# A change to a kernel

A Trainium2 kernel in raw Bass. Each change is traced through the code before it is run; then its result is given, and at the end why.

## The inputs

From the reference program:

~~~python
kernel_name = 'mk_sandwich_d1_jaxref_r4_4d6cee'
~~~

The reference program's inputs, by name, type and shape:

~~~text
L0_attn_x: float32 [8, 512, 256]
L0_attn_norm_w: float32 [256]
L0_attn_norm_b: float32 [256]
L0_attn_in_w: float32 [1024, 256]
L0_attn_in_b: float32 [1024]
L0_attn_conv_w: float32 [512, 1, 4]
L0_attn_conv_b: float32 [512]
L0_attn_xproj_w: float32 [33, 512]
L0_attn_A_log: float32 [16]
L0_attn_D: float32 [512]
L0_attn_out_w: float32 [256, 512]
L0_attn_out_b: float32 [256]
L0_ffn_n1_w: float32 [256]
L0_ffn_n2_w: float32 [256]
L0_ffn_wq: float32 [256, 256]
L0_ffn_wk: float32 [256, 256]
L0_ffn_wv: float32 [256, 256]
L0_ffn_wo: float32 [256, 256]
L0_ffn_qn_w: float32 [16]
L0_ffn_kn_w: float32 [16]
L0_ffn_gate_w: float32 [4, 256]
L0_ffn_e0_up: float32 [512, 256]
L0_ffn_e0_down: float32 [256, 512]
L0_ffn_e1_w1: float32 [512, 256]
L0_ffn_e1_w2: float32 [512, 256]
L0_ffn_e1_down: float32 [256, 512]
L0_ffn_e2_l1: float32 [512, 256]
L0_ffn_e2_l2: float32 [512, 512]
L0_ffn_e2_l3: float32 [512, 512]
L0_ffn_e2_l4: float32 [256, 512]
L0_ffn_e3_down: float32 [256, 256]
L0_ffn_e3_up: float32 [512, 256]
L0_ffn_e3_out: float32 [256, 512]
~~~

## The kernel

This version passes the check below. Parts that the changes do not touch are left out, as marked.

~~~python
from contextlib import ExitStack
import concourse.bass as bass
from concourse import mybir
F32 = mybir.dt.float32
F32R = mybir.dt.float32r
BF16 = mybir.dt.bfloat16
U32 = mybir.dt.uint32
I32 = mybir.dt.int32
ACT = mybir.ActivationFunctionType
ALU = mybir.AluOpType
AX = mybir.AxisListType
P = 128
EPS_LN = 1e-5
EPS_RMS = 1.1920929e-07
MASKED = -1e30
class Links:
    def __init__(self, eng, sem, per):
        self.eng, self.sem, self.per, self.base, self.k = eng, sem, per, 0, 0
    def batch(self, b):
        assert self.k in (0, self.per), (self.k, self.per)
        self.base, self.k = b * self.per, 0
    def __call__(self, ins):
        self.k += 1
        ins.then_inc(self.sem, 1)
        self.eng.wait_ge(self.sem, self.base + self.k)
# ... lines 26 to 69 left out
def alone(eng, passed):
    eng.sem_inc(passed, 1)
# ... lines 72 to 75 left out
def mixer_attention_experts(nc, d, scratch, out):
    B, T, D = d["x"].shape
    NT = T // P
# ... lines 79 to 81 left out
    HD = 16
# ... lines 83 to 86 left out
    ZM = 64
# ... lines 88 to 95 left out
    with ExitStack() as ctx:
        def sem(name):
            return ctx.enter_context(nc.semaphore(name))
# ... lines 99 to 101 left out
        with ExitStack() as first:
            def sb(name, shape, dt=F32):
                return first.enter_context(nc.sbuf_tensor(name, shape, dt))
# ... lines 105 to 118 left out
            for name, n in (("norm_w", KC), ("norm_b", KC), ("in_b", 2 * IC), ("conv_w", 4 * IC),
                            ("conv_b", IC), ("D", IC), ("n1_w", KC), ("qn_w", 1), ("kn_w", 1)):
                at[name] = vecs[:, col:col + n]
                col += n
            b_in = sb("b_in", [P, 2 * IC])
            d2 = sb("d2", [P, IC])
            out_b = sb("out_b", [P, D])
            x = sb("x_sb", [P, NT, D])
            u = sb("u", [P, NT, D])
            z = sb("z", [P, NT, D])
            zT_h, zT_l = sb("zT_h", [P, KC, T], F32R), sb("zT_l", [P, KC, T], F32R)
            xi = sb("xi", [P, IC, T + 3])
            xc = sb("xc", [P, IC, T])
# ... lines 132 to 142 stand in the diff
            ms, rqk, nt = (sb(n, [P, NT * 2 * H]) for n in ("ms", "rqk", "nt"))
            qkT = sb("qkT", [P, 2, 2, T], F32R)
            v2 = sb("v2", [P, NT, D])
            v = sb("v", [P, NT, H, 32])
            qS, kS = sb("qS", [P, SLOTS, 2, T], F32R), sb("kS", [P, SLOTS, 2, T], F32R)
            mxs = sb("mxs", [P, 2, 8])
            nm = sb("nm", [P, 2, 16], F32R)
            nmT = sb("nmT", [16, 2, P], F32R)
            pt = sb("pt", [P, PTS, T])
            oTs = sb("oTs", [P, T])
            rc = sb("rc", [P, NT, 4])
            otok = sb("otok", [P, NT, D])
            oT = sb("oT", [P, KC, T])
            w_stage = pt[:, 0:8, :].rearrange("p s t -> p (s t)")
            win_f = w_stage[:, 0:KC * 2 * DI].rearrange("p (k n) -> p k n", k=KC)
# ... lines 158 to 168 stand in the diff
            def in_order(table):
                return [f"{name}{i}" for slot in range(NPAIR * UNITS) for name in table for i in due(table, name, slot)]
            f_order, o_order = in_order(FRONT), in_order(ODD)
            fb = Banks(banks[0:3], [sem(f"front_full{i}") for i in range(3)],
                       [sem(f"front_moved{i}") for i in range(3)], f_order)
            ob = Banks(banks[3:4], [sem("o_full")], [sem("o_moved")], o_order)
            mx_bank, st_bank = banks[4:6], banks[6:8]
            mx_full, mx_read = sem("mx_full"), sem("mx_read")
            st_full, exp_done = sem("st_full"), sem("exp_done")
            w_loaded, consts, w_hi, bias_mm, w_ready = (
                sem(n) for n in ("w_loaded", "consts", "w_hi", "bias_mm", "w_ready"))
            x_loaded, x1_stored, xin_stored = sem("x_loaded"), sem("x1_stored"), sem("xin_stored")
# ... lines 181 to 186 stand in the diff
            v_placed = sem("v_placed")
            stacked = [sem(f"stacked{i}") for i in range(SLOTS)]
            nm_ready = sem("nm_ready")
            rows = [sem("rows0"), sem("rows1")]
            o_sums, res_loaded, xr_stored = sem("o_sums"), sem("res_loaded"), sem("xr_stored")
            dve_mix, dve_qk, dve_pre = sem("dve_mix"), sem("dve_qk"), sem("dve_pre")
            pool_mix, pool_pre = sem("pool_mix"), sem("pool_pre")
            pool_x, pool_u, dve_x = sem("pool_x"), sem("pool_u"), sem("dve_x")
            passed = sem("passed")
            def units(descending):
                w = (lambda i: (i + 1) * P) if descending else (lambda j: (NT - j) * P)
                full, three, two, one = (3, 2, 1, 0) if descending else (0, 1, 2, 3)
                res = []
# ... lines 200 to 225 left out
            def has_next(b):
                return not isinstance(b, int) or b < B - 1
            def is_first(b):
                return isinstance(b, int) and b == 0
            with nc.Block() as block:
                @block.sync
                def _(sp):
                    for dst, src in ((win_f, d["in_w"]), (wqkv_f, d["wqkv"]), (wout[:], d["out_w"]),
                                     (wo[:], d["wo"]), (wc, d["xproj_w"][:, :, 1 + HD:1 + 2 * HD]),
                                     (vecs[:], d["vecs"]), (out_b[:], d["out_b"])):
                        sp.dma_start(dst, src).then_inc(w_loaded, 16)
                    def store_qk(t, b):
                        for c in range(4):
                            fb.wait_moved(sp, t, f"qt{c}")
                            alone(sp, passed)
                            for part in range(2):
                                if c < 2:
                                    dst = q_dram[one(b), :, part, :, c, :].rearrange("b r d t -> (b r) d t")
                                else:
                                    dst = k_dram[one(b), :, :, part, c - 2, :].rearrange("b r d t -> (b r) d t")
                                sp.dma_start(dst, qkT[:, c % 2, part, :].bitcast(F32)).then_inc(qk_out[c % 2], 16)
                    def stack(b, pair):
                        s = pair % SLOTS
                        if pair == 0:
                            sp.wait_ge(qk_out[0], 64 * b + 64)
                            sp.wait_ge(qk_out[1], 64 * b + 64)
                            alone(sp, passed)
                        if pair >= SLOTS or not is_first(b):
                            sp.wait_ge(st_full, b * PU + (pair - SLOTS + 1) * UNITS)
                            alone(sp, passed)
# ... lines 256 to 263 left out
                    def load_residual(t, b):
                        ob.wait_full(sp, t, "t-1")
                        alone(sp, passed)
                        sp.wait_ge(xin_stored, 16 * (b + 1))
                        alone(sp, passed)
                        sp.dma_start(otok[:], of_batch(xr_dram, b)).then_inc(res_loaded, 16)
                    def store_xr(t, b):
                        ob.wait_moved(sp, t, "wo-1")
                        alone(sp, passed)
# ... lines 273 to 291 left out
                def _(pool):
                    nc.gpsimd.memset(ident[:], 0.0)
                    nc.gpsimd.memset(mask_q[:], 0.0)
                    nc.gpsimd.memset(mask_k[:], 0.0)
                    nc.gpsimd.memset(minus_half[:], -0.5)
                    nc.gpsimd.memset(v[:], 1.0)
                    nc.gpsimd.memset(xi[:], 0.0).then_inc(pool_pre, 1)
                    pool.wait_ge(pool_pre, 1)
                    nc.gpsimd.affine_select(out=ident[:], in_=ident[:], compare_op=ALU.not_equal, fill=1.0,
                                            base=0, pattern=[[-1, P]], channel_multiplier=1)
                    nc.gpsimd.affine_select(out=mask_q[:], in_=mask_q[:], compare_op=ALU.is_ge, fill=MASKED,
                                            base=0, pattern=[[-1, P]], channel_multiplier=1)
                    nc.gpsimd.affine_select(out=mask_k[:], in_=mask_k[:], compare_op=ALU.is_ge, fill=MASKED,
# ... lines 305 to 314 stand in the diff
                        link(tt(t, var, r0, ALU.mult))
                        link(tt(e, t, r0, ALU.mult))
# ... lines 317 to 323 stand in the diff
                                      op0=ALU.subtract, op1=ALU.mult)
                        return last
                    def load_x(b):
                        if not is_first(b):
                            pool.wait_ge(x1_ready, b)
                            alone(pool, passed)
                        pool.dma_start(x[:], of_batch(x_dram, b)).then_inc(x_loaded, 16)
# ... lines 331 to 337 stand in the diff
                            alone(pool, passed)
                        ulink.batch(b)
                        ulink(normed(u, x, mv, 0))
                        for i in range(NT):
                            last = tt(u[:, i, :], u[:, i, :], out_b[:], ALU.add)
                        last.then_inc(ub_ready, 1)
                    def place_v(t, b, tail):
                        fb.wait_moved(pool, t - 1, "v3")
                        fb.wait_moved(pool, t - 1, "v2")
                        fb.wait_moved(pool, t - 1, "v1")
                        if tail is not None:
                            ob.wait_full(pool, t, "pv-0")
                        alone(pool, passed)
                        for i in range(NT):
                            last = nc.gpsimd.tensor_copy(v[:, i, :, 0:HD], v2[:, i, :].rearrange("p (h d) -> p h d", d=HD))
                        last.then_inc(v_placed, 1)
                    def turn(t, tail, att, nxt, qkv, mix):
                        if is_first(mix):
                            load_x(mix)
                            xlink.batch(mix)
                            scales_of_x(mix)
                        if mix is not None:
                            make_u(mix)
                        if att is not None:
                            place_v(t, att, tail)
                        if mix is not None:
                            b = mix
                            link.batch(b)
                            pool.wait_ge(silu_done, b + 1)
                            for c in range(IC):
                                last = tt(sz[:, c, :], sz[:, c, :], xc[:, c, :], ALU.mult)
                            last.then_inc(p_ready, 1)
# ... lines 370 to 381 stand in the diff
                            normed(xin, u, mv1, 3).then_inc(xin_ready, 1)
                            pool.dma_start(of_batch(x1_dram, b), u[:]).then_inc(x1_stored, 16)
                            pool.wait_ge(xin_ready, b + 1)
                            alone(pool, passed)
                            pool.dma_start(of_batch(xr_dram, b), xin).then_inc(xin_stored, 16)
                    all_turns(pool, turn)
                    pool.wait_ge(x1_stored, 16 * B)
                    pool.wait_ge(xin_stored, 16 * B)
                @block.scalar
                def _(act):
                    activation, copy = nc.scalar.activation, ACT.Copy
                    for s in fb.moved + ob.moved:
                        act.sem_inc(s, 1)
                    act.sem_inc(exp_done, 2)
                    act.wait_ge(w_loaded, 16 * 7)
                    activation(win_h[:], win_f, copy)
                    activation(wqkv_h[:], wqkv_f, copy).then_inc(w_hi, 1)
                    act.wait_ge(w_ready, 1)
# ... lines 400 to 405 stand in the diff
                        fb.now_moved(activation(dst, bank[:], ACT.Identity, bias=b_in[:, m:m + 1]), f"in{m}")
                    def silus(t, b):
                        act.wait_ge(conv_done, b + 1)
                        for m in range(3):
                            fb.wait_moved(act, t, f"in{2 * IC - 1 - m}")
                        activation(sz[:], sz[:], ACT.Silu)
                        activation(xc[:], xc[:], ACT.Silu).then_inc(silu_done, 1)
                    def gate(t):
                        bank = fb.wait_full(act, t, "gate0")
                        fb.now_moved(activation(th[:], bank[:], ACT.Tanh, scale=0.5), "gate0")
                    def raw_and_squares(t, b, i):
                        bank = fb.wait_full(act, t, f"qk{i}")
# ... lines 418 to 420 left out
                    def qk_transposed(t, b, c):
                        if c >= 2 or not is_first(b):
                            act.wait_ge(qk_out[c % 2], b * 64 + (c // 2) * 32)
                        move_hi(t, f"qt{c}", qkT[:, c % 2, 0, :], at["qn_w"] if c < 2 else at["kn_w"], qk_hi)
                    def values(t, b, i):
                        bank = fb.wait_full(act, t, f"v{i}")
                        if i == 0 and not is_first(b):
                            act.wait_ge(v_placed, b)
                        fb.now_moved(activation(v2[:, i, :], bank[:, 0:D], copy), f"v{i}")
                    def minus_max(t, b, pair, slot_pair):
                        bank = ob.wait_full(act, t, f"mt{slot_pair - 1}")
                        if pair >= 2 or not is_first(b):
                            act.wait_ge(rows[pair % 2], b * (NPAIR * 8) + (pair // 2) * 16)
                        ob.now_moved(activation(nmT[:, pair % 2, :], bank[0:16, 0:P], copy), f"mt{slot_pair - 1}")
                    def exps(b, pair, n):
                        k = pair * UNITS + n
                        act.wait_ge(st_full, b * PU + k + 1)
                        activation(pt[:, k % PTS, :], st_bank[k % 2][:], ACT.Exp).then_inc(exp_done, 1)
                    def o_move(t, use, dst):
# ... lines 440 to 445 stand in the diff
                                exps(att, p, n)
                            if tail is not None:
                                if due(ODD, "pv-", slot):
                                    o_move(t, "pv-0", oTs[:])
                                for c in due(ODD, "t-", slot):
                                    o_move(t, f"t-{c}", oT[:, c, :])
                            if att is not None:
                                for g in due(ODD, "pv", slot):
                                    o_move(t, f"pv{g}", oTs[:])
                            if n == MT and of_pair(att, nxt, p + 1) is not None:
                                minus_max(t, *of_pair(att, nxt, p + 1), p + 1)
                            if mix is not None:
                                for c in due(FRONT, "zt", slot):
                                    move_hi(t, f"zt{c}", zT_h[:, c, :], at["norm_w"][:, c:c + 1], z_hi)
                                for m in due(FRONT, "in", slot):
                                    in_proj(t, m)
                            if qkv is not None:
                                for c in due(FRONT, "ht", slot):
# ... lines 464 to 469 stand in the diff
                                for i in due(FRONT, "qk", slot):
                                    raw_and_squares(t, qkv, i)
                            if qkv is not None:
                                for i in due(FRONT, "v", slot):
                                    values(t, qkv, i)
                                for c in due(FRONT, "qt", slot):
                                    qk_transposed(t, qkv, c)
# ... lines 477 to 483 stand in the diff
                    dve.sem_inc(sq_summed, 2)
                    nc.vector.memset(qS[:].bitcast(F32), 0.0)
                    nc.vector.memset(kS[0:SR].bitcast(F32), 0.0)
                    nc.vector.memset(kS[SR:P].bitcast(F32), 1.0)
                    dve.wait_ge(w_loaded, 16 * 7)
                    ts(wout[:], wout[:], 0.5, None, op0=ALU.mult)
                    ts(d2[:], at["D"], 2.0, 1.0, op0=ALU.mult, op1=ALU.add)
                    ts(at["qn_w"], at["qn_w"], float(HD) ** -0.5, None, op0=ALU.mult)
                    nc.vector.tensor_reduce(gate_col[:], wc, AX.X, ALU.add).then_inc(dve_pre, 1)
                    dve.wait_ge(dve_pre, 1)
                    for c in range(IC):
                        ts(wgate[:, c, :], gate_col[:, c:c + 1].to_broadcast([P, P]), 1.0 / HD, None, op0=ALU.mult)
                    dve.wait_ge(w_hi, 1)
                    tt(win_l[:], win_f, win_h[:].bitcast(F32), ALU.subtract)
# ... lines 498 to 523 stand in the diff
                        fb.now_moved(stt(dst, bank[:], w, hi.bitcast(F32), ALU.mult, ALU.subtract), use)
                    def conv(t, b, step):
                        if step == 0 and not is_first(b):
                            dve.wait_ge(xin_stored, 16 * b)
                        j = step % 4
                        for m in range(2 * (step // 4), 2 * (step // 4) + 2):
                            w = at["conv_w"][:, 4 * m + j:4 * m + j + 1]
                            if j == 0:
                                fb.wait_moved(dve, t, f"in{m}")
                                last = ts(xc[:, m, :], xi[:, m, 0:T], w, at["conv_b"][:, m:m + 1], op0=ALU.mult, op1=ALU.add)
                            else:
                                last = stt(xc[:, m, :], xi[:, m, j:j + T], w, xc[:, m, :], ALU.mult, ALU.add)
                        if step < 7:
                            link(last)
                        else:
                            last.then_inc(conv_done, 1)
                    def y(t, b):
                        fb.wait_moved(dve, t, "gate0")
                        dve.wait_ge(p_ready, b + 1)
                        for c in range(IC):
                            last = stt(sz[:, c, :], th[:], d2[:, c:c + 1], sz[:, c, :], ALU.add, ALU.mult)
                        last.then_inc(y_ready, 1)
                    def mixer_out(t, b, k):
                        dve.wait_ge(ub_ready, b + 1)
                        bank = fb.wait_full(dve, t, f"out{k}")
                        fb.now_moved(tt(z[:, 2 * k:2 * k + 2, :], bank[:].rearrange("p (i d) -> p i d", d=D),
                                        u[:, 2 * k:2 * k + 2, :], ALU.add), f"out{k}")
# ... lines 551 to 570 stand in the diff
                                                AX.X, ALU.add).then_inc(sq_summed, 1)
                    def guess_rsqrt(b):
                        dve.wait_ge(sq_summed, b * NT + NT + 2)
                        qlink(ts(ms[:], ms[:], 1.0 / HD, EPS_RMS, op0=ALU.mult, op1=ALU.add))
                        qlink(ts(rqk[:].bitcast(I32), ms[:].bitcast(I32), -0.5, float(0x5f3759df), op0=ALU.mult, op1=ALU.add))
                    def newton(b, step):
                        qlink(tt(nt[:], rqk[:], rqk[:], ALU.mult))
                        qlink(stt(nt[:], nt[:], -0.5, ms[:], ALU.mult, ALU.mult))
                        qlink(stt(rqk[:], nt[:], 1.5, rqk[:], ALU.add, ALU.mult))
                    def scale_qk():
                        for i in range(NT):
                            a = qk_raw[:, i, :].rearrange("p (h d) -> p h d", d=HD)
                            last = tt(a, a, rqk[:, i * 2 * H:(i + 1) * 2 * H].unsqueeze(2).to_broadcast([P, 2 * H, HD]), ALU.mult)
# ... lines 584 to 595 left out
                    def minus_max(b, pair):
                        k, m = b * NPAIR + pair, mxs[:, pair % 2, :]
                        dve.wait_ge(mx_read, b * PU + (pair + 1) * UNITS + 2)
                        ts(nm[:, pair % 2, 0:8], m, -1.0, None, op0=ALU.mult).then_inc(nm_ready, 1)
                        dve.wait_ge(nm_ready, 2 * k + 1)
                        stt(nm[:, pair % 2, 8:16], m, -1.0, nm[:, pair % 2, 0:8].bitcast(F32),
                            ALU.mult, ALU.subtract).then_inc(nm_ready, 1)
                    def o_norm(t, b, g, use):
                        bank = ob.wait_full(dve, t, use)[:].rearrange("p (i q e) -> p i q e", q=4, e=32)
                        if g == 0 and not is_first(b):
# ... lines 606 to 608 left out
                        for e in range(2):
                            pair = 2 * g + e
                            dst = otok[:].rearrange("p i (h f) -> p i h f", h=2)[:, :, :, HD * pair:HD * (pair + 1)]
                            last = tt(dst, bank[:, :, 2 * e:2 * e + 2, 0:HD],
                                      rc[:, :, 2 * e:2 * e + 2].unsqueeze(3).to_broadcast([P, NT, 2, HD]), ALU.mult)
                        ob.now_moved(last, use)
                    def wo_add(t, b, k):
                        bank = ob.wait_full(dve, t, f"wo-{k}")
                        dve.wait_ge(res_loaded, 16 * (b + 1))
                        dst = otok[:, 2 * k:2 * k + 2, ZM:]
                        ob.now_moved(tt(dst, bank[:, 0:2 * DO].rearrange("p (i d) -> p i d", d=DO), dst, ALU.add), f"wo-{k}")
                    def turn(t, tail, att, nxt, qkv, mix):
                        if mix is not None:
# ... lines 622 to 628 stand in the diff
                            p, n = slot // UNITS, slot % UNITS
                            if of_pair(att, nxt, p + 2) is not None:
                                maxima(*of_pair(att, nxt, p + 2), n)
                                if n == 4:
                                    minus_max(*of_pair(att, nxt, p + 2))
                            if tail is not None:
                                if due(ODD, "ot-", slot):
                                    o_norm(t, tail, 3, "ot-0")
                                for k in due(ODD, "wo-", slot):
                                    wo_add(t, tail, k)
                            if att is not None:
                                for g in due(ODD, "ot", slot):
                                    o_norm(t, att, g, f"ot{g}")
                            if mix is not None:
                                if slot == Y:
# ... lines 644 to 651 stand in the diff
                            if qkv is not None:
                                for c in due(FRONT, "ht", slot):
                                    move_lo(t, f"ht{c}", zT_l[:, c, :], zT_h[:, c, :], at["n1_w"][:, c:c + 1],
                                            h_hi, qkv * KC + c + 1)
                                for i in due(FRONT, "qk", slot - 1):
                                    sum_squares(t, i)
                                if slot == GUESS:
                                    guess_rsqrt(qkv)
                                for k in range(3):
                                    if slot == (GUESS, *NEWTON)[k]:
                                        newton(qkv, k)
                                if slot == SCALE:
                                    scale_qk()
                                for c in due(FRONT, "qt", slot):
                                    w = at["qn_w"] if c < 2 else at["kn_w"]
                                    move_lo(t, f"qt{c}", qkT[:, c % 2, 1, :], qkT[:, c % 2, 0, :], w, qk_hi, qkv * 4 + c + 1)
                            if mix is not None:
                                step = slot - FRONT["in"][1] - 1
                                if 0 <= step < 8:
                                    conv(t, mix, step)
                                for k in due(FRONT, "out", slot - 1):
# ... lines 673 to 686 stand in the diff
                    mm = nc.tensor.matmul
                    def split(out_ap, stat, mov):
                        for c in range(KC):
                            (sh, sl), (mh, ml) = stat(c), mov(c)
                            for s, m in ((sh, mh), (sh, ml), (sl, mh)):
                                last = mm(out_ap, s, m, start=(c == 0 and s is sh and m is mh), stop=(c == KC - 1 and s is sl))
                        return last
                    def transposes(bank, sources):
                        for i, src in enumerate(sources):
                            last = nc.tensor.transpose(bank[:, i * P:(i + 1) * P], src, ident[:])
                        return last
                    pe.wait_ge(w_loaded, 16 * 7)
# ... lines 699 to 705 left out
                    def z_transposes(t, b, c, src, name, ready):
# ... lines 707 to 709 left out
                        fb.now_full(transposes(bank, [src[:, i, c * P:(c + 1) * P] for i in range(NT)]), f"{name}{c}")
                    def in_proj(t, m):
                        if m == 0:
                            for c in range(KC):
                                fb.wait_moved(pe, t, f"zt{c}")
# ... lines 715 to 718 left out
                    def gate(t, b):
# ... lines 720 to 739 left out
                    def qk(t, i):
                        if i == 0:
                            for c in range(KC):
                                fb.wait_moved(pe, t, f"ht{c}")
# ... lines 744 to 804 left out
                    def turn(t, tail, att, nxt, qkv, mix):
                        fb.start(pe, t)
                        ob.start(pe, t)
                        for slot in range(PU):
# ... lines 809 to 829 left out
                            if mix is not None:
                                for c in due(FRONT, "zt", slot):
                                    z_transposes(t, mix, c, z, "zt", z_ready)
                                for m in due(FRONT, "in", slot):
                                    in_proj(t, m)
                            if qkv is not None:
                                for c in due(FRONT, "ht", slot):
                                    z_transposes(t, qkv, c, hz, "ht", hz_ready)
                            if mix is not None and due(FRONT, "gate", slot):
                                gate(t, mix)
                            if qkv is not None:
                                for i in due(FRONT, "qk", slot):
                                    qk(t, i)
                                for i in due(FRONT, "v", slot):
                                    qkv_product(t, f"v{i}", i, slice(2 * D, 3 * D))
                                for c in due(FRONT, "qt", slot):
                                    qk_transposes(t, qkv, c)
                            if mix is not None:
                                for i in range(2):
                                    for k in due(FRONT, "out", slot - i):
# ... lines 850 to 854 left out
def experts(nc, ctx, d, banks, x1_dram, xr_dram, out_dram):
    B, _, NT, D = out_dram.shape
# ... lines 857 to 860 left out
    ZM = D - DO
    E = 4
    LARGEST = 3.4028234663852886e38
    def sb(name, shape, dt=F32):
        return ctx.enter_context(nc.sbuf_tensor(name, shape, dt))
    def sem(name):
        return ctx.enter_context(nc.semaphore(name))
# ... lines 868 to 894 left out
    st6, mvf = sb("st6_f", [P, NT, 6]), sb("mv_f", [P, NT, 2])
# ... lines 896 to 907 left out
    UB = Banks(banks[0:4], [sem(f"up_full{i}") for i in range(4)], [sem(f"up_moved{i}") for i in range(4)],
               2 + len(up_units))
    DB = Banks(banks[4:7], [sem(f"down_full{i}") for i in range(3)], [sem(f"down_moved{i}") for i in range(3)], 9)
    down_order = [0, 1, 3, 2]
    D_USE = {(e, k): 1 + 2 * n + k for n, e in enumerate(down_order) for k in range(2)}
    w_in = [sem(f"w_in{i}") for i in range(len(UPS))]
    w2_loaded, consts2, w_hi2, w_lo2 = sem("w2_loaded"), sem("consts2"), sem("w_hi2"), sem("w_lo2")
    x_in = [sem("x_in0"), sem("x_in1")]
    sq_in, rms_scale, xz_ready, xf_hi = sem("sq_in"), sem("rms_scale"), sem("xz_ready"), sem("xf_hi")
    exact_ready, lo_ready = sem("exact_ready"), sem("lo_ready")
    shifted, ex_ready = sem("shifted"), sem("ex_ready")
    f_stats, f_scale, out_ready = sem("f_stats"), sem("f_scale"), sem("out_ready")
    stored = [sem("stored0"), sem("stored1")]
    dve2, pool_e1, pool_ef = sem("dve2"), sem("pool_e1"), sem("pool_ef")
    passed2 = sem("passed2")
# ... lines 923 to 929 left out
    with nc.Block() as block:
        @block.sync
        def _(sp):
            for n, s in zip(UPS, w_in):
                sp.dma_start(stage[n], d[n]).then_inc(s, 16)
            for dst, src in [(down[n][:], d[n]) for n in DOWNS] + [(gate_w[:], d["gate_w"]), (n2_w[:], d["n2_w"])]:
                sp.dma_start(dst, src).then_inc(w2_loaded, 16)
# ... lines 937 to 941 left out
            with sp.Fori(0, B // 2 - 1) as k:
                for par in range(2):
                    b = 2 * k + par
                    sp.wait_ge(out_ready, b + 1)
                    alone(sp, passed2)
                    sp.dma_start(of_batch(out_dram, b), x1[:, par, :, :]).then_inc(stored[par], 16)
                    sp.wait_ge(stored[par], 16 * k + 16)
                    alone(sp, passed2)
# ... lines 950 to 958 left out
        def _(pool):
# ... lines 960 to 965 left out
            tt, ts = nc.gpsimd.tensor_tensor, nc.gpsimd.tensor_scalar
            def head(b):
                pool.wait_ge(sq_in, b + 1)
                alone(pool, passed2)
                ts(e1[:], ssx[:], 1.0 / D, EPS_RMS, op0=ALU.mult, op1=ALU.add).then_inc(pool_e1, 1)
                pool.wait_ge(pool_e1, b + 1)
                tt(r2[:], e1[:], minus_half[:], ALU.pow).then_inc(rms_scale, 1)
            def turn(b, nxt, par):
# ... lines 974 to 976 left out
                alone(pool, passed2)
                ts(ef[:], mvf[:, :, 1], EPS_LN, None, op0=ALU.add).then_inc(pool_ef, 1)
                pool.wait_ge(pool_ef, b + 1)
                tt(rf[:], ef[:], minus_half[:], ALU.pow).then_inc(f_scale, 1)
# ... lines 981 to 983 left out
        def _(act):
# ... lines 985 to 992 left out
            def move_xf_hi(b):
                for c in range(KC):
                    t = UB.wait_full(act, b, c)
                    activation(xf[0][:, c, :], t[:], copy, scale=n2_w[:, c:c + 1]).then_inc(xf_hi, 1)
# ... lines 997 to 1032 left out
        def _(dve):
            tt, ts, stt = nc.vector.tensor_tensor, nc.vector.tensor_scalar, nc.vector.scalar_tensor_tensor
            reduce = nc.vector.tensor_reduce
            link = Links(dve, dve2, 16)
            dve.sem_inc(lo_ready, 2)
            def head(b, par):
                dve.wait_ge(rms_scale, b + 1)
                wait_loaded(dve, b, par)
                for i in range(NT):
                    last = ts(xz[:, i, :], xr[:, par, i, :], r2[:, i:i + 1], None, op0=ALU.mult)
                last.then_inc(xz_ready, 1)
            def move_xf_lo(b):
                for c in range(KC):
                    t = UB.wait_full(dve, b, c)
                    dve.wait_ge(xf_hi, b * KC + c + 1)
                    UB.now_moved(stt(xf[1][:, c, :], t[:], n2_w[:, c:c + 1], xf[0][:, c, :].bitcast(F32),
                                     ALU.mult, ALU.subtract), c)
            def wide(a):
                return a.unsqueeze(2).to_broadcast([P, NT, E])
            def logits(b):
# ... lines 1053 to 1057 left out
                link(tt(finite[:], raw[:], raw[:], ALU.is_equal))
                alone(dve, passed2)
                link(nc.vector.copy_predicated(lg[:], finite[:], raw[:]))
                link(ts(lg[:], lg[:], LARGEST, -LARGEST, op0=ALU.min, op1=ALU.max))
                link(reduce(m1[:], lg[:], AX.X, ALU.max))
                tt(dl[:], lg[:], wide(m1[:]), ALU.subtract).then_inc(shifted, 1)
            def choose(b):
                dve.wait_ge(ex_ready, b + 1)
                link(reduce(s1[:], ex[:], AX.X, ALU.add))
                link(nc.vector.reciprocal(i1[:], s1[:]))
                link(tt(pr[:], ex[:], wide(i1[:]), ALU.mult))
                for e in range(E):
                    if e > 0:
                        last = tt(beats[:, :, e, 0:e], pr[:, :, 0:e], pr[:, :, e:e + 1].to_broadcast([P, NT, e]), ALU.is_ge)
                    if e < E - 1:
                        last = tt(beats[:, :, e, e + 1:], pr[:, :, e + 1:], pr[:, :, e:e + 1].to_broadcast([P, NT, E - 1 - e]), ALU.is_gt)
                link(last)
                link(reduce(rank[:], beats[:], AX.X, ALU.add))
                link(stt(wts[:], rank[:], 2.0, pr[:], ALU.is_lt, ALU.mult))
                link(reduce(s2[:], wts[:], AX.X, ALU.add))
                link(ts(s2[:], s2[:], 1e-8, None, op0=ALU.add))
                link(nc.vector.reciprocal(i2[:], s2[:]))
                link(tt(wts[:], wts[:], wide(i2[:]), ALU.mult))
            def up(b, n, count):
                name, m, _, kind = up_units[n]
                if kind == "split":
# ... lines 1084 to 1087 left out
                    tt(split_into[name][1][:, m, :], exact[:, k % 2, :], split_into[name][0][:, m, :].bitcast(F32),
                       ALU.subtract).then_inc(lo_ready, 1)
                elif kind == "times":
                    t = UB.wait_full(dve, b, 2 + n)
                    UB.wait_moved(dve, b, 1 + n)
                    UB.now_moved(tt(hid[1][:, m, :], t[:], gates[:, m % 2, :], ALU.mult), 2 + n)
            def combine(b, par):
                for n, e in enumerate(down_order):
                    for k in range(2):
# ... lines 1097 to 1099 left out
                        for i in range(2):
                            acc = xr[:, par, 2 * k + i, ZM:]
                            last = stt(acc, t[:, i * DO:(i + 1) * DO], wts[:, 2 * k + i, e:e + 1], acc, ALU.mult, ALU.add)
                        DB.now_moved(last, D_USE[e, k])
            def last_norm(b, par):
                for k in range(2):
                    DB.wait_moved(dve, b, D_USE[down_order[-1], k])
                for i in range(NT):
                    last = nc.vector.bn_stats(st6[:, i, :], xr[:, par, i, :])
                link(last)
                alone(dve, passed2)
                for i in range(NT):
                    last = nc.vector.bn_aggr(mvf[:, i, :], st6[:, i, :])
                last.then_inc(f_stats, 1)
                dve.wait_ge(f_scale, b + 1)
                for i in range(NT):
                    last = ts(xr[:, par, i, :], xr[:, par, i, :], mvf[:, i, 0:1], rf[:, i:i + 1], op0=ALU.subtract, op1=ALU.mult)
                link(last)
                tt(x1[:, par, :, :], x1[:, par, :, :], xr[:, par, :, :], ALU.add).then_inc(out_ready, 1)
            def turn(b, nxt, par):
                link.batch(b)
# ... lines 1121 to 1134 left out
            for n, name in enumerate(UPS):
                dve.wait_ge(w_hi2, n + 1)
                tt(up_l[name][:], stage[name], up_h[name][:].bitcast(F32), ALU.subtract).then_inc(w_lo2, 1)
# ... lines 1138 to 1141 left out
        def _(pe):
# ... lines 1143 to 1150 left out
            def gate(b):
# ... lines 1152 to 1187 left out
            def turn(b, nxt, par):
                gate(b)
# ... lines 1190 to 1240 left out
~~~

## The check

Each version is built for the chip and then run in the instruction-level simulator with its race detector on. The run must end, and the outputs must be finite and agree with the reference within bounds. A version can fail by a data race, a semaphore race, a deadlock, NaN or inf, wrong values, a read of memory that it has not written, or a refusal by the build. The simulator fills memory that was never written with NaN and refuses most reads of bytes that still belong to an earlier tile.

## Change 1, to the kernel above

~~~diff
--- before.py
+++ after.py
@@ -132,11 +132,11 @@
             xin = xc[:, 0:2, :].rearrange("p c t -> p (c t)").rearrange("p (i d) -> p i d", d=D)
             sz = sb("sz", [P, IC, T])
             th = sb("th", [P, T])
-            st6 = sb("st6", [P, NT, 6])
+            st6 = sb("st6", [P, 3, NT, 6])
             mv = sb("mv", [P, NT, 2])
             mv1 = sb("mv1", [P, NT, 2])
             mvf = sb("mvf", [P, NT, 2])
-            sm = sb("sm", [P, 8, NT])
+            sm = sb("sm", [P, 11, NT])
             hz = sb("hz", [P, NT, D])
             qk_raw = sb("qk_raw", [P, NT, 2 * D])
             sq = sb("sq", [P, 2, T])
@@ -158,11 +158,11 @@
             wqkv_f = w_stage[:, KC * 2 * DI:KC * 2 * DI + KC * 3 * D].rearrange("p (k n) -> p k n", k=KC)
             wc = pt[:, 8:8 + IC * HD // T + 1, :].rearrange("p s t -> p (s t)")[:, 0:IC * HD].rearrange("p (c d) -> p c d", c=IC)
             MT = 1
-            FRONT = {"zt": [0, 0], "in": [3, 4, 5, 6, 7, 8, 9, 10], "ht": [12, 12], "gate": [15],
+            FRONT = {"zt": [0, 0], "in": [2, 3, 4, 5, 6, 7, 8, 9], "ht": [12, 12], "gate": [15],
                      "qk": [14, 14, 14, 16], "v": [27, 28, 29, 30], "qt": [22, 22, 24, 25], "out": [18, 20]}
             ODD = {"pv-": [2], "ot-": [4], "t-": [7, 9], "wo-": [12, 17], "pv": [14, 24, 34], "ot": [22, 27, 38],
                    "mt": [UNITS * p + MT for p in range(NPAIR)]}
-            SILU, Y, STATS_OUT, X1, HZ, STATS, NORM = 13, 16, 23, 26, 33, 34, 37
+            SILU, Y, STATS_OUT, X1, HZ, STATS, NORM = 13, 16, 23, 25, 32, 33, 37
             GUESS, NEWTON, SCALE = 17, (18, 18), 19
             def due(table, name, slot):
                 return [i for i, s in enumerate(table[name]) if s == slot]
@@ -181,6 +181,7 @@
             stats, scales, z_ready, z_hi = sem("stats"), sem("scales"), sem("z_ready"), sem("z_hi")
             conv_done, silu_done, p_ready, y_ready = (
                 sem(n) for n in ("conv_done", "silu_done", "p_ready", "y_ready"))
+            out_normed = sem("out_normed")
             ub_ready, x1_ready, xin_ready, hz_ready = sem("ub_ready"), sem("x1_ready"), sem("xin_ready"), sem("hz_ready")
             h_hi, sq_summed, qk_normed, qk_hi = sem("h_hi"), sem("sq_summed"), sem("qk_normed"), sem("qk_hi")
             qk_out = [sem("qk_out0"), sem("qk_out1")]
@@ -305,10 +306,14 @@
                                             base=0, pattern=[[1, P]], channel_multiplier=-1).then_inc(pool_pre, 1)
                     pool.wait_ge(pool_pre, 2)
                     nc.gpsimd.tensor_copy(ident16[:], ident[:]).then_inc(consts, 1)
-                    link, xlink, ulink = Links(pool, pool_mix, 7), Links(pool, pool_x, 6), Links(pool, pool_u, 1)
+                    link, xlink, ulink = Links(pool, pool_mix, 11), Links(pool, pool_x, 8), Links(pool, pool_u, 1)
                     tt, ts = nc.gpsimd.tensor_tensor, nc.gpsimd.tensor_scalar
                     half = minus_half
-                    def two_norms(link, m_v, r0, rs, eps_out):
+                    def shift(link, m_v, r, minus_mr):
+                        link(tt(sm[:, 7, :], m_v[:, :, 0], r, ALU.mult))
+                        alone(pool, passed)
+                        ts(minus_mr, sm[:, 7, :], -1.0, None, op0=ALU.mult).then_inc(scales, 1)
+                    def two_norms(link, m_v, r0, rs, minus_mr, eps_out):
                         var, e, t = m_v[:, :, 1], sm[:, 6, :], sm[:, 7, :]
                         link(ts(e, var, EPS_LN, None, op0=ALU.add))
                         link(tt(r0, e, half[:, 0:NT], ALU.pow))
@@ -317,7 +322,8 @@
                         alone(pool, passed)
                         link(ts(t, e, eps_out, None, op0=ALU.add))
                         link(tt(e, t, half[:, 0:NT], ALU.pow))
-                        tt(rs, e, r0, ALU.mult).then_inc(scales, 1)
+                        link(tt(rs, e, r0, ALU.mult))
+                        shift(link, m_v, rs, minus_mr)
                     def normed(dst, src, m_v, scale):
                         for i in range(NT):
                             last = ts(dst[:, i, :], src[:, i, :], m_v[:, i, 0:1], sm[:, scale, i:i + 1],
@@ -331,7 +337,7 @@
                     def scales_of_x(b):
                         pool.wait_ge(stats, b * 3 + 1)
                         alone(pool, passed)
-                        two_norms(xlink, mv, sm[:, 0, :], sm[:, 1, :], EPS_LN)
+                        two_norms(xlink, mv, sm[:, 0, :], sm[:, 1, :], sm[:, 8, :], EPS_LN)
                     def make_u(b):
                         if not is_first(b):
                             pool.wait_ge(x1_stored, 16 * b)
@@ -370,12 +376,13 @@
                             pool.wait_ge(stats, b * 3 + 2)
                             alone(pool, passed)
                             link(ts(sm[:, 6, :], mvf[:, :, 1], EPS_LN, None, op0=ALU.add))
-                            tt(sm[:, 2, :], sm[:, 6, :], half[:, 0:NT], ALU.pow).then_inc(scales, 1)
+                            link(tt(sm[:, 2, :], sm[:, 6, :], half[:, 0:NT], ALU.pow))
+                            shift(link, mvf, sm[:, 2, :], sm[:, 9, :])
                             if has_next(b):
                                 load_x(b + 1)
                             pool.wait_ge(stats, b * 3 + 3)
                             alone(pool, passed)
-                            two_norms(link, mv1, sm[:, 3, :], sm[:, 4, :], EPS_RMS)
+                            two_norms(link, mv1, sm[:, 3, :], sm[:, 4, :], sm[:, 10, :], EPS_RMS)
                             if has_next(b):
                                 xlink.batch(b + 1)
                                 scales_of_x(b + 1)
@@ -400,6 +407,20 @@
                     def move_hi(t, use, dst, w, ready):
                         bank = fb.wait_full(act, t, use)
                         activation(dst, bank[:], copy, scale=w).then_inc(ready, 1)
+                    def normed(b, which, dst, src, r, minus_mr):
+                        act.wait_ge(scales, b * 3 + which + 1)
+                        for i in range(NT):
+                            last = activation(dst[:, i, :], src[:, i, :], ACT.Identity, scale=sm[:, r, i:i + 1],
+                                              bias=sm[:, minus_mr, i:i + 1])
+                        return last
+                    def make_z(b):
+                        if not is_first(b):
+                            act.wait_ge(x1_ready, b)
+                        normed(b, 0, z, x, 1, 8).then_inc(z_ready, 1)
+                    def norm_out(b):
+                        normed(b, 1, z, z, 2, 9).then_inc(out_normed, 1)
+                    def make_h(b):
+                        normed(b, 2, hz, u, 4, 10).then_inc(hz_ready, 1)
                     def in_proj(t, m):
                         bank = fb.wait_full(act, t, f"in{m}")
                         dst = xi[:, m, 3:] if m < IC else sz[:, m - IC, :]
@@ -440,6 +461,8 @@
                         bank = ob.wait_full(act, t, use)
                         ob.now_moved(activation(dst, bank[:], copy), use)
                     def turn(t, tail, att, nxt, qkv, mix):
+                        if is_first(mix):
+                            make_z(mix)
                         for slot in range(PU):
                             p, n = slot // UNITS, slot % UNITS
                             if att is not None:
@@ -464,6 +487,12 @@
                                     move_hi(t, f"ht{c}", zT_h[:, c, :], at["n1_w"][:, c:c + 1], h_hi)
                             if mix is not None and slot == SILU:
                                 silus(t, mix)
+                            if mix is not None and slot == X1:
+                                norm_out(mix)
+                            if mix is not None and slot == HZ:
+                                make_h(mix)
+                            if mix is not None and slot == NORM and has_next(mix):
+                                make_z(mix + 1)
                             if mix is not None and due(FRONT, "gate", slot):
                                 gate(t)
                             if qkv is not None:
@@ -477,7 +506,7 @@
                     all_turns(act, turn)
                 @block.vector
                 def _(dve):
-                    link, qlink = Links(dve, dve_mix, 2 + 7 + 1), Links(dve, dve_qk, 11)
+                    link, qlink = Links(dve, dve_mix, 2 + 7), Links(dve, dve_qk, 11)
                     xlink = Links(dve, dve_x, 1)
                     tt, ts, stt = nc.vector.tensor_tensor, nc.vector.tensor_scalar, nc.vector.scalar_tensor_tensor
                     dve.sem_inc(mx_read, 2)
@@ -498,26 +527,18 @@
                     tt(wqkv_l[:], wqkv_f, wqkv_h[:].bitcast(F32), ALU.subtract)
                     dve.wait_ge(bias_mm, 1)
                     tt(b_in[:], mx_bank[0][:, 0:2 * IC], at["in_b"], ALU.add).then_inc(w_ready, 1)
-                    def normed(dst, src, m_v, scale):
+                    def row_stats(link, src, m_v, which):
                         for i in range(NT):
-                            last = ts(dst[:, i, :], src[:, i, :], m_v[:, i, 0:1], sm[:, scale, i:i + 1],
-                                      op0=ALU.subtract, op1=ALU.mult)
-                        return last
-                    def row_stats(link, src, m_v):
-                        for i in range(NT):
-                            last = nc.vector.bn_stats(st6[:, i, :], src[:, i, :])
+                            last = nc.vector.bn_stats(st6[:, which, i, :], src[:, i, :])
                         link(last)
                         alone(dve, passed)
                         for i in range(NT):
-                            last = nc.vector.bn_aggr(m_v[:, i, :], st6[:, i, :])
+                            last = nc.vector.bn_aggr(m_v[:, i, :], st6[:, which, i, :])
                         last.then_inc(stats, 1)
                     def norm_in(b):
                         dve.wait_ge(x_loaded, 16 * (b + 1))
                         xlink.batch(b)
-                        row_stats(xlink, x, mv)
-                    def make_z(b):
-                        dve.wait_ge(scales, b * 3 + 1)
-                        normed(z, x, mv, 1).then_inc(z_ready, 1)
+                        row_stats(xlink, x, mv, 0)
                     def move_lo(t, use, dst, hi, w, ready, count):
                         bank = fb.wait_full(dve, t, use)
                         dve.wait_ge(ready, count)
@@ -551,20 +572,15 @@
                     def out_stats(t):
                         fb.wait_moved(dve, t, "out0")
                         fb.wait_moved(dve, t, "out1")
-                        row_stats(link, z, mvf)
-                    def make_x1(b):
-                        dve.wait_ge(scales, b * 3 + 2)
-                        link(normed(z, z, mvf, 2))
+                        row_stats(link, z, mvf, 1)
                     def add_x1(b, i):
+                        dve.wait_ge(out_normed, b + 1)
                         ins = tt(u[:, 2 * i:2 * i + 2, :], x[:, 2 * i:2 * i + 2, :], z[:, 2 * i:2 * i + 2, :], ALU.add)
                         if i == 1:
                             ins.then_inc(x1_ready, 1)
                     def x1_stats(b):
                         dve.wait_ge(x1_ready, b + 1)
-                        row_stats(link, u, mv1)
-                    def make_h(b):
-                        dve.wait_ge(scales, b * 3 + 3)
-                        normed(hz, u, mv1, 4).then_inc(hz_ready, 1)
+                        row_stats(link, u, mv1, 2)
                     def sum_squares(t, i):
                         fb.wait_moved(dve, t, f"qk{i}")
                         nc.vector.tensor_reduce(ms[:, i * 2 * H:(i + 1) * 2 * H], sq[:, i % 2, :].rearrange("p (h d) -> p h d", d=HD),
@@ -622,7 +638,6 @@
                             link.batch(mix)
                         if is_first(mix):
                             norm_in(mix)
-                            make_z(mix)
                         if qkv is not None:
                             qlink.batch(qkv)
                         for slot in range(PU):
@@ -644,8 +659,6 @@
                                     y(t, mix)
                                 if slot == STATS and has_next(mix):
                                     norm_in(mix + 1)
-                                if slot == NORM and has_next(mix):
-                                    make_z(mix + 1)
                                 for c in due(FRONT, "zt", slot):
                                     move_lo(t, f"zt{c}", zT_l[:, c, :], zT_h[:, c, :], at["norm_w"][:, c:c + 1],
                                             z_hi, mix * KC + c + 1)
@@ -673,14 +686,10 @@
                                     mixer_out(t, mix, k)
                                 if slot == STATS_OUT:
                                     out_stats(t)
-                                if slot == X1:
-                                    make_x1(mix)
                                 if slot in (X1 + 1, X1 + 2):
                                     add_x1(mix, slot - X1 - 1)
                                 if slot == X1 + 3:
                                     x1_stats(mix)
-                                if slot == HZ:
-                                    make_h(mix)
                     all_turns(dve, turn)
                 @block.tensor
                 def _(pe):
~~~

### Trace

1. The hunks, in order.
   - `st6` grows to [P, 3, NT, 6] and `sm` to [P, 11, NT].
   - The `"in"` slots move from 3..10 to 2..9; X1 becomes 25, HZ 32 and STATS 33; NORM stays 37.
   - A new semaphore `out_normed` appears.
   - Pool gets `Links` of 11 and 8, plus a `shift` that writes `sm[:, 7]` and a row for -m·r, and that now increments `scales`.
   - `two_norms` links `rs` and calls `shift`.
   - `scales_of_x` uses row 8, the mvf part row 9, and the mv1 part row 10.
   - ACT gains `normed`, `make_z`, `norm_out` and `make_h`, and calls them at turn start and at slots 25, 32 and 37.
   - DVE loses `normed`, `make_z`, `make_x1` and `make_h`, and its `Links` drops to 9.
   - `row_stats` gets an index; `add_x1` waits for `out_normed`.

2. Do the link counts meet `assert self.k in (0, self.per)`? `two_norms` had e, r0, t, e, t, e, which is 6. With `link(tt(rs...` and the link inside `shift` it is 8, matching `xlink`. Pool's `link` has the mvf ts, the pow and the shift, 3, plus 8, giving 11. DVE's `link` has seven conv steps (0..6), one in `out_stats` and one in `x1_stats`, giving 9. All match.

3. Does `scales` still rise three times a batch? Each `shift` ends in one `.then_inc(scales, 1)`, and the old increments on `rs` and on `sm[:, 2]` are gone. For b=0 the values are 1 (x), 2 (mvf), 3 (mv1); `scales_of_x(1)` then gives 4. ACT waits for `b * 3 + which + 1`: 1, 2, 3, then 4 for `make_z(1)`. The counts agree.

4. Are the new operands legal and written? ACTIVATE takes scale and bias as per-partition pointers, and rows 8, 9 and 10 lie within 11. Each is written before its `scales` increment, together with the linked r row. r·x + (-m·r) equals (x-m)·r. `sm[:, 7]` is reused only after its last reader `tt(e, t, ...)` has been linked. Growth in SBUF is a few hundred bytes per partition.

5. Is z ordered? `make_z(b+1)` on ACT overwrites z, which DVE's `add_x1(b)` reads. `act.wait_ge(x1_ready, b)` with argument b+1 demands both adds of batch b. `norm_out` is in place: it follows `scales` 3b+2, which follows `stats` 3b+2 from DVE's aggregation of z. `add_x1` waits for `out_normed >= b+1`. This closes.

6. Is x ordered? `load_x(b+1)` waits for `x1_ready >= b+1`. That follows `out_normed`, which ACT issues after `make_z(b)`; the Trainium skill's ScalarE page and its PSUM page describe the ACT queue as strict FIFO, and the waited increment belongs to a later engine instruction. So the `make_z(b)` read is finished.

7. Are the sm rows rewritten too soon? Rows 1 and 8 for b+1 are written after `stats` 3b+4, well downstream of z(b). Rows 2 and 9 of b+1 come after `silu_done >= b+2`, which ACT signals after `norm_out(b)`. Rows 4 and 10, read by `make_h(b)`, are rewritten in the next turn, also after that `silu_done` wait. These close.

8. hz: PE reads hz(b-1) at slot 12, and ACT's own `fb.wait_full(act, t, "ht...")` in `move_hi` precedes `make_h(b)` at slot 32. Fine.

9. u: the reader `make_h(b)` has moved from DVE to ACT. The next writer of u is Pool, `ulink(normed(u, x, mv, 0))` in `make_u(b+1)`. What used to order them? DVE ran `make_h` at slot 33, then `norm_in(b+1)` at slot 34, whose `stats` increment to 3b+4 Pool awaits in `scales_of_x(b+1)`. The DVE order carried the guarantee. Now `norm_in(b+1)` is still DVE's, at slot 33, while `make_h(b)` is on ACT, at slot 32.

10. Does any Pool wait between `scales` 3b+3 and `make_u(b+1)` depend on ACT's read? Take b=0. Pool increments `scales` to 3; ACT may then start `make_h(0)`. Pool goes on: `pool.wait_ge(stats, 4)` (DVE, needing `x_loaded` 32), `normed(xin, u, ...)`, the x1 DMA, `xin_ready >= 1` (Pool's own), the xr DMA. Turn 1 has mix=1; `is_first(1)` is false, so `make_u(1)` comes first: `wait_ge(x1_stored, 16)`, which is Pool's own DMA, then `alone`, which only increments, then the write of `u[:, 0, :]`. `place_v` and `silu_done >= 2` stand after `make_u`. None of these is raised by ACT after `make_h(0)`.

11. Can DVE's `stats` 4 imply it through another path? It would need DVE, before `norm_in(1)`, to wait on something ACT issues after `make_h`. In turn 0 there is no attention batch, and DVE's mix waits by slot 33 are fb moves, `ub_ready`, `out_normed` (ACT slot 25), `x1_ready` and `x_loaded`. All ACT items among them precede slot 32. In a middle turn, exps of slot 32 run before `make_h` in that slot; the score banks are two deep, so PE reaching its slot-33 work asks at most for older exps. The PE body is partly left out, but turn 0 does not need it. `hz_ready` is not awaited by Pool or DVE in any printed line.

12. So `make_h(b)` on ACT reads all four rows of u with `scales >= 3b+3` as its only gate, and Pool overwrites u for b+1 with no order after it. ACT could still be held at an earlier slot while Pool advances. The body of `all_turns` is left out; printed counters run across batches without reset, and nothing printed shows a barrier between turns.

13. Remaining places. The earlier `"in"` slots keep the bank order zt, zt, in0 and so on. `conv` step 0 runs at slot 4, after in0 and in1 at slots 2 and 3. Step 4 at slot 8 needs in2 and in3, which are at slots 4 and 5. Deadlock: ACT slot 25 needs DVE slot 23, ACT 32 needs DVE 28, ACT 37 needs DVE 33; each lies earlier, so no cycle shows.

14. Weighing: counts, values and progress hold up. The one fault is the lost order between ACT's read of u in `make_h(b)` and Pool's write of u in `make_u(b+1)`. It exists for every pair of successive batches, from b=0 on. A race detector that goes by ordering should report it even if the timing happens to be benign. The forecast is a data race on u.

Verdict before the run: it fails with a data race (chance of passing: 14 in 100).

### Result

The version failed with a data race.

~~~text
RaceCondition: Single-core race (core 0)
WRITE(u) without proper synchronization with prior op READ(u) which is Activation instruction #24, but this WRITE is only synchronized with Activation instructions through #23.
Prior Instruction I-1140 : ACT Activation wait:S[scales]>=3 out=[dt.float32@hz_set:[[1024, 128], [1, 256]]] in=[dt.float32@u_set:[[1024, 128], [1, 256]], dt.float32@sm_set+40:[[44, 128], [1, 1]], dt.float32@sm_set+16:[[44, 128], [1, 1]], 0] func=ActivationFunctionType.Identity 
Current Instruction I-671 :  PL TensorScalarPtr out=[dt.float32@u_set:[[1024, 128], [1, 256]]] in=[dt.float32@x_sb_set:[[1024, 128], [1, 256]], dt.float32@mv_set:[[8, 128], [1, 1]], dt.float32@sm_set:[[44, 128], [1, 1]]] op0=AluOpType.subtract reverse0=False op1=AluOpType.mult reverse1=False apply_transpose=False is_tensor_scalar_addr=False is_scalar_tensor_tensor=False is_tensor_tensor_scan=False negate_second_output=False 
~~~

## Trying a fix

Steps 9 to 12 found this. ACT #24, I-1140, is a `make_h(0)` read of `u` behind `scales`>=3; Pool's I-671 is the `normed(u, x, mv, 0)` write of `make_u(1)`, ordered only through #23. `make_u` needs a wait for `hz_ready` of the previous batch.

~~~diff
--- before.py
+++ after.py
@@ -342,4 +342,5 @@
                         if not is_first(b):
                             pool.wait_ge(x1_stored, 16 * b)
+                            pool.wait_ge(hz_ready, b)
                             alone(pool, passed)
                         ulink.batch(b)
~~~

`make_h(b - 1)` raises `hz_ready` to b on its last activation, so all four reads precede Pool's write. Later increments come from ACT after the counted ones, so the count is safe. The wait sits in the branch for later batches, and ACT's slot 32 needs only Pool work of its own or earlier turns, so a deadlock is unlikely. No `Links` count or space changes. A second lost order behind the first remains the main risk, mostly in left-out lines. Chance of passing: 87 in 100.

The patched version passed the check.

The run confirms that the race is gone and that no second fault or deadlock showed under the check; the patched version was not run on a chip. The patch cures the fault: Pool now waits for the last `hz_ready` increment of the batch before. It gives up the overlap of ACT's `make_h` with Pool's next `make_u`. A wait on DVE before `norm_in(mix + 1)` would also restore the order, but it would hold DVE as well; it was not tried.

## Why change 1 failed

The rule is that the next writer of a buffer needs an order after its reader, on whichever engine that reader now runs. It comes from the code and the message. In the passing kernel DVE's queue put `norm_in(b + 1)` behind `make_h`, and Pool's `stats` wait covered both. The Trainium skill's big-picture page calls unsynced access by independent engines a real hazard, so a chip could compute `hz` from the next batch's `u`.

The trace in hindsight. Steps 9 and 10 decided it, and they hold.

Step 6 is false where it says "ScalarE page and its PSUM page describe the ACT queue as strict FIFO": the pages that say so are the PSUM and TensorE pages.

Step 4 is too broad where it says that `sm[:, 7]` is reused only after its last reader `tt(e, t, ...)` has been linked. That holds for the `shift` inside `two_norms`. At the `mvf` `shift` and at the start of each later `two_norms`, the last reader is the unlinked `ts(minus_mr, sm[:, 7, :], ...)` of the `shift` before. A later Pool instruction is linked before `sm[:, 7]` is written again, so no fault follows.

Step 11 is false in "DVE's mix waits by slot 33 are fb moves, `ub_ready`, `out_normed`": `y` also waits for `p_ready` and `move_lo` for `z_hi`, and `move_lo` and `mixer_out` wait for full banks. None of these needs ACT's slot 32, so the finding stands.

Step 11's remark on PE and the score banks, and step 12's on `all_turns`, rested on left-out lines. The message is for b=0, so it settles only that nothing left out orders the read between turns 0 and 1. Turn 0 has no attention batch, so the remark on the score banks in a middle turn stays untested. The patched version, which differs by one wait, ran to its end and supports the progress found in step 13.

To carry over. When a read moves to another engine, list the next writer of each buffer it reads and check that this writer is ordered after the new reader, directly or through a chain of waits. A wait on later work of the old engine no longer covers it, unless that work itself comes after the new reader through a wait.
